# A change to a kernel

A Trainium2 kernel in raw Bass. Each change is traced through the code before it is run; then its result is given, and at the end why.

## The inputs

From the reference program:

~~~python
kernel_name = 'mk_xattn_ffn_d1_seqx_r8_0ba293'
~~~

The reference program's inputs, by name, type and shape:

~~~text
x: float32 [32, 64, 512]
ctx_4096: float32 [32, 64, 512]
L0_xattn_Wq: float32 [64, 64]
L0_xattn_bq: float32 [64]
L0_xattn_Wk: float32 [64, 64]
L0_xattn_bk: float32 [64]
L0_xattn_Wv: float32 [64, 64]
L0_xattn_bv: float32 [64]
L0_xattn_Wo: float32 [64, 64]
L0_xattn_bo: float32 [64]
L0_ffn_gate_w: int32 [512, 1792]
L0_ffn_gate_z: int32 [4, 1792]
L0_ffn_gate_s: float32 [4, 1792]
L0_ffn_up_w: int32 [512, 1792]
L0_ffn_up_z: int32 [4, 1792]
L0_ffn_up_s: float32 [4, 1792]
L0_ffn_down_w: int32 [1792, 512]
L0_ffn_down_z: int32 [14, 512]
L0_ffn_down_s: float32 [14, 512]
~~~

## The kernel

This version passes the check below. Lines that stand in the diff are not repeated here, as marked.

~~~python
from contextlib import ExitStack
import concourse.bass as bass
from concourse import mybir
F32 = mybir.dt.float32
F32R = mybir.dt.float32r
I32 = mybir.dt.int32
ALU = mybir.AluOpType
ACT = mybir.ActivationFunctionType
AX_X = mybir.AxisListType.X
P = 128
EPS = 1e-5
def xattn_ffn(nc, x, ctx, Wq, bq, Wk, bk, Wv, bv, Wo, bo,
              gate_w, gate_z, gate_s, up_w, up_z, up_s, down_w, down_z, down_s, out):
    B, D, L = x.shape
    Lh = 64
    NC = L // P
    NT = B * D // P
    I = gate_w.shape[1]
    NG = L // P
    NI = I // P
    CT = 4
    NCH = NT // CT
    CR = CT * P
    NS = NCH * NI
# ... lines 25 to 40 stand in the diff
        def sb(name, shape, dt=F32, stack=keep):
            return stack.enter_context(nc.sbuf_tensor(name, shape, dt))
        x_sb = sb("x_sb", [P, NT, L])
        wgu = sb("wgu", [P, 2, NG, I], F32R)
# ... lines 45 to 67 stand in the diff
            qT = sb("qT", [P, NC, P], F32, s1)
            kT = sb("kT", [P, NC, P], F32, s1)
            v_sb = sb("v_sb", [P, 2, 2, L], F32, s1)
# ... lines 71 to 85 stand in the diff
        s_w = [sem(f"s_w{i}") for i in range(RING)]
        s_cv = sem("s_cv")
        s_deq = sem("s_deq")
# ... lines 89 to 96 stand in the diff
        s_v = sem("s_v")
        s_qe = sem("s_qe")
        s_ke = sem("s_ke")
        s_ve = sem("s_ve")
        s_s = sem("s_s")
        s_mx = sem("s_mx")
        s_sub = sem("s_sub")
        s_exp = sem("s_exp")
        s_sum = sem("s_sum")
        s_ri = sem("s_ri")
        s_p = sem("s_p")
        s_at = sem("s_at")
        s_ate = sem("s_ate")
# ... lines 110 to 115 stand in the diff
        s_xhi = sem("s_xhi")
# ... lines 117 to 131 stand in the diff
                if n < NS:
                    uses += [("G", n, g), ("U", n, g)]
                if n >= 2:
                    uses.append(("D", n - 2, g))
            if c + 1 < NCH and 6 <= it < 6 + CT:
                uses.append(("X", c + 1, it - 6))
            if 0 < c < NCH and 3 <= it < 3 + CT:
# ... lines 139 to 147 stand in the diff
        for u in uses:
# ... lines 149 to 160 stand in the diff
            def load_x(i):
                a, b = xparts[i]
                sp.dma_start(x_sb[:, a:b, :], xf[:, a:b, :]).then_inc(s_x[i], 16)
            def load_ctx(j):
                if j >= CTXB:
                    sp.wait_ge(s_k, j - CTXB + 1)
                    sp.wait_ge(s_v, 2 * (j - CTXB + 1))
                sp.dma_start(ctx_sb[:, j % CTXB, :], cf[:, j, :]).then_inc(s_ctx[j % CTXB], 16)
            def load_piece(k):
# ... lines 170 to 177 stand in the diff
            load_ctx(1)
            load_x(2)
            load_x(3)
            k = 0
            for j in range(NT):
                if j in (1, 4):
                    load_x(4 + j // 4)
                while k < min(len(pieces), 2 * j + 3):
                    load_piece(k)
# ... lines 187 to 195 stand in the diff
            sp.wait_ge(s_out, 16 * NT)
        @block.gpsimd
        def _(pool):
            pool.memset(ident[:, :], 0.0).then_inc(s_id, 1)
            pool.wait_ge(s_id, 1)
            pool.affine_select(out=ident[:, :], in_=ident[:, :], compare_op=ALU.not_equal, fill=1.0,
# ... lines 202 to 228 stand in the diff
                    pool.tensor_tensor(acc[:, m, 1, 0, :], acc[:, m, 0, 0, :], acc[:, m, 1, 0, :],
                                       ALU.mult).then_inc(s_h, 1)
                if n < NS:
                    for a, kind in enumerate("GU"):
# ... lines 233 to 266 stand in the diff
                    act.wait_ge(s_o, j - 1)
# ... lines 268 to 291 stand in the diff
            def high(n):
                act.wait_ge(s_h, n + 1)
# ... lines 294 to 312 stand in the diff
                    high(n - 1)
                if u == ("U", NS - 1, NG - 1):
                    silu(NS - 1)
                    high(NS - 1)
# ... lines 317 to 329 stand in the diff
                if j >= 1:
                    pe.wait_ge(s_qe, j)
                for b in range(NC):
                    mm = pe.matmul(banks[:, BQ, b * P:(b + 1) * P], xn[:, j % 2, b * P:(b + 1) * P],
                                   wT[:, 0, :], start=True, stop=True)
                mm.then_inc(s_q, 1)
                pe.wait_ge(s_ctx[c], 16 * (j // CTXB + 1))
                for h in range(2):
                    if 2 * j + h > 0:
                        pe.wait_ge(s_ve, 2 * j + h)
                    r = slice(h * D, (h + 1) * D)
                    pe.matmul(banks[:, BV, :], wT[r, 3, :], ctx_sb[r, c, :],
                              start=True, stop=True).then_inc(s_v, 1)
                    if h == 0:
                        if j >= 1:
                            pe.wait_ge(s_ke, j)
                        for b in range(NC):
                            mm = pe.matmul(banks[:, BK, b * P:(b + 1) * P], ctx_sb[:, c, b * P:(b + 1) * P],
                                           wT[:, 1, :], start=True, stop=True)
                        mm.then_inc(s_k, 1)
            def scores(j):
                pe.wait_ge(s_qe, j + 1)
                pe.wait_ge(s_ke, j + 1)
                if j >= 1:
                    pe.wait_ge(s_sub, j)
                for c in range(NC):
                    for h in range(2):
                        r = slice(h * Lh, (h + 1) * Lh)
                        for b in range(2):
                            o = slice(b * D, (b + 1) * D)
                            mm = pe.matmul(banks[o, BS + h, c * D:(c + 1) * D], qT[r, c, o], kT[r, c, o],
                                           start=True, stop=True)
                mm.then_inc(s_s, 1)
            def mix(j):
# ... lines 364 to 369 stand in the diff
                                   start=True, stop=True)
                mm.then_inc(s_at, 1)
            def apply(j):
                pe.wait_ge(s_ate, j + 1)
                pe.wait_ge(s_ve, 2 * j + 2)
                if j >= 1:
                    pe.wait_ge(s_x1, j)
                for c in range(NC):
                    for h in range(2):
                        r = slice(h * Lh, (h + 1) * Lh)
                        for b in range(2):
                            o = slice(b * D, (b + 1) * D)
                            lo = (2 * c + h) * Lh
# ... lines 383 to 411 stand in the diff
                    c, it = divmod(n, NI)
# ... lines 413 to 486 stand in the diff
                for h in range(2):
                    ins = dve.scalar_tensor_tensor(
# ... lines 489 to 537 stand in the diff
                elif kind == "Y":
                    t = n * CT + g
                    dve.tensor_tensor(x_sb[:, t, :], bank, x_sb[:, t, :], ALU.add).then_inc(s_ev, 1)
# ... lines 541 to 547 stand in the diff
                        if g == 2:
                            dve.wait_ge(s_add, 2 * n + a + 1)
                        else:
                            wait_read(dve, (kind, n, g - 1))
                    dve.scalar_tensor_tensor(dst, bank, scale_of(u), dst, ALU.mult, ALU.add).then_inc(s_ev, 1)
_INS = ["x", "ctx_4096", "L0_xattn_Wq", "L0_xattn_bq", "L0_xattn_Wk", "L0_xattn_bk", "L0_xattn_Wv", "L0_xattn_bv",
        "L0_xattn_Wo", "L0_xattn_bo", "L0_ffn_gate_w", "L0_ffn_gate_z", "L0_ffn_gate_s", "L0_ffn_up_w",
        "L0_ffn_up_z", "L0_ffn_up_s", "L0_ffn_down_w", "L0_ffn_down_z", "L0_ffn_down_s"]
def kernel(**inputs):
    import numpy as np
    import concourse.bacc as bacc
    from concourse.bass_utils import run_bass_kernel_spmd
    nc = bacc.Bacc("TRN2", target_bir_lowering=False, num_devices=1)
    arrays, args = {}, []
    for name in _INS:
        a = np.ascontiguousarray(inputs[name])
        arrays[f"in_{name}"] = a
        args.append(nc.dram_tensor(f"in_{name}", a.shape, mybir.dt.from_np(a.dtype), kind="ExternalInput").ap())
    out = nc.dram_tensor("out", arrays["in_x"].shape, F32, kind="ExternalOutput").ap()
    xattn_ffn(nc, *args, out)
    return run_bass_kernel_spmd(nc, [arrays], core_ids=[0]).results[0]["out"]
~~~

## The check

Each version is built for the chip and then run in the instruction-level simulator with its race detector on. The run must end, and the outputs must be finite and agree with the reference within bounds. A version can fail by a data race, a semaphore race, a deadlock, NaN or inf, wrong values, a read of memory that it has not written, or a refusal by the build. The simulator fills memory that was never written with NaN and refuses most reads of bytes that still belong to an earlier tile. The race detector takes semaphore waits and drains, with what follows from them, as order. Queue order serves between TensorE's matmuls and transposes, except in the row-tile case below; on another engine it does not order a compute instruction's write after an earlier compute instruction's read, whatever the distance. It also counts as data races, when nothing orders them, two engines on one PSUM bank and 32-partition quadrant, reads included; two matmuls from different row tiles of one tiling mode into one bank and quadrant; and two Pool instructions in which different Q7 cores both read or both write the same 16 partitions, the cores being counted from each operand's start partition. A wait on an engine's compute instruction covers its earlier compute instructions. Most reads of SBUF or PSUM bytes last written under another tensor's name are refused, padding included.

## Change 1, to the kernel above

~~~diff
--- before.py
+++ after.py
@@ -25,16 +25,21 @@
     SCALE = 1.0 / Lh ** 0.5
     assert 2 * D == P and L == 512 and CR == 512 and down_w.shape == (I, L)
     HALF = I // 2
+    z_gu = nc.dram_tensor("z_gu", [4 * NG, HALF], F32, kind="Internal").ap()
+    z_d = nc.dram_tensor("z_d", [NI, L], F32, kind="Internal").ap()
     pieces = []
-    for m, (w, z) in enumerate(((gate_w, gate_z), (up_w, up_z))):
+    for m, w in enumerate((gate_w, up_w)):
         for g in range(NG):
             for a in range(2):
                 cols = slice(a * HALF, (a + 1) * HALF)
-                pieces.append((w[g * P:(g + 1) * P, cols], z[g:g + 1, cols], HALF, ("gu", m, g, cols)))
+                k = len(pieces)
+                pieces.append((w[g * P:(g + 1) * P, cols], z_gu[k:k + 1, :], HALF, ("gu", m, g, cols)))
+    NGU = len(pieces)
     for g in range(NI):
-        pieces.append((down_w[g * P:(g + 1) * P, :], down_z[g:g + 1, :], L, ("d", 0, g, slice(0, L))))
+        pieces.append((down_w[g * P:(g + 1) * P, :], z_d[g:g + 1, :], L, ("d", 0, g, slice(0, L))))
     RING = 3
-    NSMALL = 2 + 4 + 3 + 10
+    CTXB = 2
+    HELP = [(), (3,)]
     with ExitStack() as keep:
         def sem(name):
             return keep.enter_context(nc.semaphore(name))
@@ -45,23 +50,24 @@
         wd = sb("wd", [P, NI, L], F32R)
         xT = sb("xT", [P, 2, 2, NG, CR], F32R)
         xn2 = sb("xn2", [P, 2, L])
+        wraw = xn2[0:D, 0, 0:4 * D].rearrange("o (m i) -> o m i", m=4)
+        s_raw = xn2[:, 1, 0:2 * P].rearrange("r (a p) -> r a p", a=2)
         ident = sb("ident", [P, P])
-        wraw = sb("wraw", [P, 4, P])
         wT = sb("wT", [P, 4, P])
         bqk = sb("bqk", [P, 2, D])
         bvo = sb("bvo", [P, 2])
-        s_raw = sb("s_raw", [P, 2, P])
         sgu = sb("sgu", [P, 2, NG, NI])
         sd = sb("sd", [P, NI, NC])
+        zf = sb("zf", [32 + NI, HALF])
+        NSL = NT + 4
         st6 = sb("st6", [P, 2, 6])
-        mv = sb("mv", [P, 2, NT, 2])
-        ve = sb("ve", [P, 2, NT])
-        rs = sb("rs", [P, 2, NT])
-        power = sb("power", [P, 1])
+        mv = sb("mv", [P, NSL, 2, 2])
+        ve = sb("ve", [P, NSL, 2])
+        rs = sb("rs", [P, NSL, 2])
+        power = sb("power", [P, 2])
         mx = sb("mx", [P, 2 * NC])
         sm = sb("sm", [P, 2 * NC])
         ri = sb("ri", [P, 2 * NC])
-        CTXB = 2
         with ExitStack() as s1:
             ctx_sb = sb("ctx_sb", [P, CTXB, L], F32, s1)
             xn = sb("xn", [P, 2, L], F32, s1)
@@ -71,15 +77,21 @@
             pe_ = sb("pe_", [P, NC, 2, Lh], F32, s1)
             p_sb = sb("p_sb", [P, NC, 2, Lh], F32, s1)
             aT = sb("aT", [P, NC, P], F32, s1)
-            w_in = sb("w_in", [P, RING, 2, HALF], I32, s1)
+            wq_in = sb("wq_in", [P, RING, HALF], I32, s1)
+            wz_in = sb("wz_in", [P, RING, HALF], F32, s1)
         with ExitStack() as s2:
             acc = sb("acc", [P, 2, 2, 2, CR], F32, s2)
             hr = sb("hr", [P, 2, 2, CR], F32R, s2)
             yT = sb("yT", [P, 2, NC, CR], F32, s2)
+            yadd = sb("yadd", [P, CR], F32, s2)
         banks = keep.enter_context(nc.psum_tensor("banks", [P, 8, 512], F32))
         BQ, BK, BV, BS, BA, BO = 0, 1, 2, 3, 5, 6
-        s_zero = sem("s_zero")
-        s_small = sem("s_small")
+        s_wsm = sem("s_wsm")
+        s_bias = sem("s_bias")
+        s_sc = sem("s_sc")
+        s_z = sem("s_z")
+        s_zc = sem("s_zc")
+        s_zs = sem("s_zs")
         s_id = sem("s_id")
         s_x = [sem(f"s_xin{i}") for i in range(6)]
         s_ctx = [sem(f"s_ctx{i}") for i in range(CTXB)]
@@ -89,8 +101,8 @@
         s_tr = sem("s_tr")
         s_wT = sem("s_wT")
         s_ln = sem("s_ln")
-        s_var = [sem("s_var1"), sem("s_var2")]
-        s_rs = [sem("s_rs1"), sem("s_rs2")]
+        s_var = sem("s_var")
+        s_rs = sem("s_rs")
         s_xn = sem("s_xn")
         s_q = sem("s_q")
         s_k = sem("s_k")
@@ -110,6 +122,9 @@
         s_o = sem("s_o")
         s_x1 = sem("s_x1")
         s_xn2 = sem("s_xn2")
+        s_x0 = sem("s_x0")
+        s_x0hi = sem("s_x0hi")
+        s_x0lo = sem("s_x0lo")
         s_fill = sem("s_fill")
         s_ea = sem("s_ea")
         s_ev = sem("s_ev")
@@ -117,15 +132,16 @@
         s_silu = sem("s_silu")
         s_hi = sem("s_hi")
         s_add = sem("s_add")
+        s_yadd = sem("s_yadd")
         s_h = sem("s_h")
         s_lo = sem("s_lo")
         s_out = sem("s_out")
-        xf = x.rearrange("b d l -> (b d) l").rearrange("(t p) l -> p t l", p=P)
-        cf = ctx.rearrange("b d l -> (b d) l").rearrange("(t p) l -> p t l", p=P)
-        of = out.rearrange("b d l -> (b d) l").rearrange("(t p) l -> p t l", p=P)
+        def tiles(a):
+            return a.rearrange("b d l -> (b d) l").rearrange("(t p) l -> p t l", p=P)
+        xf, cf, of = tiles(x), tiles(ctx), tiles(out)
         xparts = [(0, 1), (1, 2), (2, 4), (4, 8), (8, 12), (12, 16)]
         xpart = {t: i for i, (a, b) in enumerate(xparts) for t in range(a, b)}
-        uses = [("X", 0, t) for t in range(CT)]
+        uses = []
         for n in range(NS + 2):
             c, it = divmod(n, NI)
             for g in range(NG):
@@ -139,9 +155,15 @@
                 uses.append(("Y", c - 1, it - 3))
         uses += [("Y", NCH - 1, t) for t in range(CT)]
         index = {u: i for i, u in enumerate(uses)}
+        EARLY = (BS, BA)
+        X0AT = 6
+        def held(s):
+            return (0 if s < NT else 1), (2 if s >= 4 else 1)
+        def helped(n, g):
+            return n % NI > 0 and g in HELP[n % len(HELP)]
         def reader(u):
             kind, n, g = u
-            if kind in "GU" and g < 2 or kind == "D" and n % NI == 0:
+            if kind in "GU" and g < 2 or kind == "D" and (n % NI == 0 or helped(n, g)):
                 return "scalar"
             return "vector"
         freed, count = {}, {"scalar": 0, "vector": 0}
@@ -149,12 +171,24 @@
             count[reader(u)] += 1
             freed[u] = count[reader(u)]
         read_sem = {"scalar": s_ea, "vector": s_ev}
+        helps = {}
+        for n in range(NS):
+            for g in range(NC):
+                if helped(n, g):
+                    helps[n, g] = len(helps) + 1
         def wait_read(eng, u):
             eng.wait_ge(read_sem[reader(u)], freed[u])
+        def wait_sum(eng, n, g):
+            if (n, g) in helps:
+                eng.wait_ge(s_yadd, helps[n, g])
+            else:
+                wait_read(eng, ("D", n, g))
         def scale_of(u):
             kind, n, g = u
             it = n % NI
             return sd[:, it, g:g + 1] if kind == "D" else sgu[:, "GU".index(kind), g, it:it + 1]
+        def blocks(bank):
+            return banks[:, bank, :].rearrange("p (c r) -> p c r", c=NC)
         block = keep.enter_context(nc.Block())
         @block.sync
         def _(sp):
@@ -170,8 +204,10 @@
                 w, z, n, _ = pieces[k]
                 if k >= RING:
                     sp.wait_ge(s_deq, k - RING + 1)
-                sp.dma_start(w_in[:, k % RING, 0, 0:n], w).then_inc(s_w[k % RING], 16)
-                sp.dma_start(w_in[:, k % RING, 1, 0:n], z.partition_broadcast(P)).then_inc(s_w[k % RING], 16)
+                sp.dma_start(wq_in[:, k % RING, 0:n], w).then_inc(s_w[k % RING], 16)
+                if k == 0:
+                    sp.wait_ge(s_zs, 32)
+                sp.dma_start(wz_in[:, k % RING, 0:n], z.partition_broadcast(P)).then_inc(s_w[k % RING], 16)
             load_x(0)
             load_ctx(0)
             load_x(1)
@@ -187,9 +223,6 @@
                     k += 1
                 if j + CTXB < NT:
                     load_ctx(j + CTXB)
-            while k < len(pieces):
-                load_piece(k)
-                k += 1
             for t in range(NT):
                 wait_read(sp, ("Y", t // CT, t % CT))
                 sp.dma_start(of[:, t, :], x_sb[:, t, :]).then_inc(s_out, 16)
@@ -202,27 +235,26 @@
                                base=0, pattern=[[-1, P]], channel_multiplier=1).then_inc(s_id, 1)
             pool.memset(power[:, :], -0.5).then_inc(s_id, 1)
             pool.wait_ge(s_id, 3)
-            def rstd(m, j):
-                pool.wait_ge(s_var[m], j + 1)
-                pool.tensor_tensor(rs[:, m, j:j + 1], ve[:, m, j:j + 1], power[:, :], ALU.pow).then_inc(s_rs[m], 1)
+            def rstd(s):
+                pool.wait_ge(s_var, s + 1)
+                a, b = held(s)
+                pool.tensor_tensor(rs[:, s, a:b], ve[:, s, a:b], power[:, 0:b - a], ALU.pow).then_inc(s_rs, 1)
             def dequantise(k):
                 _, _, n, (where, m, g, cols) = pieces[k]
                 pool.wait_ge(s_cv, k + 1)
+                pool.wait_ge(s_w[k % RING], 32 * (k // RING + 1))
                 dst = wgu[:, m, g, cols] if where == "gu" else wd[:, g, cols]
-                pool.tensor_tensor(dst, w_in[:, k % RING, 0, 0:n].bitcast(F32), w_in[:, k % RING, 1, 0:n].bitcast(F32),
+                pool.tensor_tensor(dst, wq_in[:, k % RING, 0:n].bitcast(F32), wz_in[:, k % RING, 0:n],
                                    ALU.subtract).then_inc(s_deq, 1)
-            rstd(0, 0)
-            rstd(0, 1)
+            for t in range(3):
+                rstd(t)
             for j in range(NT):
-                if j + 2 < NT:
-                    rstd(0, j + 2)
-                if j >= 1:
-                    rstd(1, j - 1)
                 for k in range(2 * j, min(2 * j + 2, len(pieces))):
                     dequantise(k)
-            rstd(1, NT - 1)
-            for n in range(NS + 1):
-                if n > 0:
+                rstd(j + 3)
+            rstd(NT + 3)
+            for n in range(NS + 2):
+                if 0 < n <= NS:
                     m = (n - 1) % 2
                     pool.wait_ge(s_silu, n)
                     wait_read(pool, ("U", n - 1, NG - 1))
@@ -233,34 +265,44 @@
                         wait_read(pool, (kind, n, 1))
                         pool.tensor_tensor(acc[:, n % 2, a, 0, :], acc[:, n % 2, a, 0, :],
                                            acc[:, n % 2, a, 1, :], ALU.add).then_inc(s_add, 1)
-                if n > 0:
+                for g in range(NC):
+                    if n >= 2 and helped(n - 2, g):
+                        wait_read(pool, ("D", n - 2, g))
+                        wait_sum(pool, n - 3, g)
+                        y = yT[:, (n - 2) // NI % 2, g, :]
+                        pool.tensor_tensor(y, y, yadd[:, :], ALU.add).then_inc(s_yadd, 1)
+                if 0 < n <= NS:
                     pool.wait_ge(s_hi, n)
                     pool.tensor_tensor(hr[:, m, 1, :], acc[:, m, 1, 0, :], hr[:, m, 0, :].bitcast(F32),
                                        ALU.subtract).then_inc(s_lo, 1)
         @block.scalar
         def _(act):
-            small = [(bqk[:, 0, :], bq.rearrange("(a o) -> a o", a=1).partition_broadcast(P)),
-                     (bqk[:, 1, :], bk.rearrange("(a o) -> a o", a=1).partition_broadcast(P))]
-            col = lambda v: v.rearrange("(o a) -> o a", a=1)
+            def load(s, dst, src):
+                act.dma_start(dst, src).then_inc(s, 16)
+            def rows_of(v, p):
+                return v.rearrange("g (t p) -> (g t) p", p=p)
+            load(s_wsm, wraw[:, 0, :], Wq)
+            load(s_wsm, wraw[:, 1, :], Wk)
+            load(s_wsm, wraw[:, 3, :], Wv)
+            load(s_wsm, wraw[:, 2, :], Wo)
+            zi = zf[:, :].bitcast(I32)
+            load(s_z, zi[0:2 * NG, :], rows_of(gate_z, HALF))
+            load(s_z, zi[2 * NG:4 * NG, :], rows_of(up_z, HALF))
+            load(s_z, zi[32:32 + NI, 0:L], down_z)
+            for m, v in enumerate((bq, bk)):
+                load(s_bias, bqk[:, m, :], v.rearrange("(a o) -> a o", a=1).partition_broadcast(P))
             for h in range(2):
-                rows = slice(h * D, (h + 1) * D)
-                small += [(bvo[rows, 0:1], col(bv)), (bvo[rows, 1:2], col(bo))]
-            rows_of = lambda s: s.rearrange("g (t p) -> (g t) p", p=P)
-            small += [(s_raw[0:NG * NI, 0, :], rows_of(gate_s)),
-                      (s_raw[NG * NI:2 * NG * NI, 0, :], rows_of(up_s)),
-                      (s_raw[0:NI * NC, 1, :], rows_of(down_s))]
-            late = []
-            for m, w in enumerate((Wq, Wk, Wo, Wv)):
-                for a in range(2):
-                    for b in range(2):
-                        if a == b or w is Wv:
-                            late.append((wraw[a * D:(a + 1) * D, m, b * D:(b + 1) * D], w))
-            for dst, src in small:
-                act.dma_start(dst, src).then_inc(s_small, 16)
-            act.wait_ge(s_zero, 1)
-            for dst, src in late:
-                act.dma_start(dst, src).then_inc(s_small, 16)
-            assert len(small) + len(late) == NSMALL
+                for m, v in enumerate((bv, bo)):
+                    load(s_bias, bvo[h * D:(h + 1) * D, m:m + 1], v.rearrange("(o a) -> o a", a=1))
+            act.wait_ge(s_z, 48)
+            act.copy(zf[0:4 * NG, :], zi[0:4 * NG, :]).then_inc(s_zc, 1)
+            act.copy(zf[32:32 + NI, 0:L], zi[32:32 + NI, 0:L]).then_inc(s_zc, 1)
+            act.wait_ge(s_zc, 2)
+            load(s_zs, z_gu, zf[0:4 * NG, :])
+            load(s_zs, z_d, zf[32:32 + NI, 0:L])
+            load(s_sc, s_raw[0:NG * NI, 0, :], rows_of(gate_s, P))
+            load(s_sc, s_raw[NG * NI:2 * NG * NI, 0, :], rows_of(up_s, P))
+            load(s_sc, s_raw[0:NI * NC, 1, :], rows_of(down_s, P))
             def take_v(j, b):
                 act.wait_ge(s_v, 2 * j + b + 1)
                 if j >= 2:
@@ -268,24 +310,29 @@
                 act.activation(v_sb[:, j % 2, b, :], banks[:, BV, :], ACT.Identity,
                                bias=bvo[:, 0:1]).then_inc(s_ve, 1)
             def convert(k):
-                n = pieces[k][2]
-                act.wait_ge(s_w[k % RING], 32 * (k // RING + 1))
-                act.copy(w_in[:, k % RING, :, 0:n].bitcast(F32), w_in[:, k % RING, :, 0:n]).then_inc(s_cv, 1)
-            act.wait_ge(s_small, 16 * NSMALL)
+                if k < len(pieces):
+                    n = pieces[k][2]
+                    act.wait_ge(s_w[k % RING], 32 * (k // RING + 1))
+                    act.copy(wq_in[:, k % RING, 0:n].bitcast(F32), wq_in[:, k % RING, 0:n]).then_inc(s_cv, 1)
+            def take_a(j):
+                act.wait_ge(s_at, j + 1)
+                act.copy(aT[:, :, :], blocks(BA)).then_inc(s_ate, 1)
+            act.wait_ge(s_bias, 96)
             take_v(0, 0)
             take_v(0, 1)
             for j in range(NT):
                 act.wait_ge(s_sub, j + 1)
                 act.activation(pe_[:, :, :, :], pe_[:, :, :, :], ACT.Exp, scale=SCALE).then_inc(s_exp, 1)
+                if X0AT <= j < X0AT + CT:
+                    t = j - X0AT
+                    act.wait_ge(s_x0, t + 1)
+                    act.copy(xT[:, 0, 0, :, t * P:(t + 1) * P], blocks(BA)).then_inc(s_x0hi, 1)
+                convert(2 * j)
                 if j + 1 < NT:
                     take_v(j + 1, 0)
+                    convert(2 * j + 1)
                     take_v(j + 1, 1)
-                for k in range(2 * j, min(2 * j + 2, len(pieces))):
-                    convert(k)
-                act.wait_ge(s_at, j + 1)
-                act.copy(aT[:, :, :], banks[:, BA, :].rearrange("p (c o) -> p c o", c=NC)).then_inc(s_ate, 1)
-            act.wait_ge(s_x1, NT)
-            act.wait_ge(s_deq, len(pieces))
+                    take_a(j)
             def silu(n):
                 wait_read(act, ("G", n, NG - 1))
                 act.activation(acc[:, n % 2, 0, 0, :], acc[:, n % 2, 0, 0, :], ACT.Silu).then_inc(s_silu, 1)
@@ -294,19 +341,29 @@
                 if n >= 2:
                     act.wait_ge(s_fill, index[("D", n - 2, NC - 1)] + 1)
                 act.copy(hr[:, n % 2, 0, :], acc[:, n % 2, 1, 0, :]).then_inc(s_hi, 1)
-            for u in uses:
+            for i, u in enumerate(uses):
                 kind, n, g = u
+                if i == EARLY[0]:
+                    take_a(NT - 1)
+                bank = banks[:, i % 8, :]
                 if kind == "X":
-                    act.wait_ge(s_fill, index[u] + 1)
-                    act.copy(xT[:, n % 2, 0, :, g * P:(g + 1) * P],
-                             banks[:, index[u] % 8, :].rearrange("p (g r) -> p g r", g=NG)).then_inc(s_xhi, 1)
+                    act.wait_ge(s_fill, i + 1)
+                    act.copy(xT[:, n % 2, 0, :, g * P:(g + 1) * P], blocks(i % 8)).then_inc(s_xhi, 1)
                 if reader(u) == "scalar":
-                    act.wait_ge(s_fill, index[u] + 1)
-                    if kind == "G" and g == 0 and n >= 2:
-                        act.wait_ge(s_lo, n - 1)
-                    dst = yT[:, n // NI % 2, g, :] if kind == "D" else acc[:, n % 2, "GU".index(kind), g, :]
-                    act.activation(dst, banks[:, index[u] % 8, :], ACT.Copy,
-                                   scale=scale_of(u)).then_inc(s_ea, 1)
+                    act.wait_ge(s_fill, i + 1)
+                    if kind == "D":
+                        if n == 0:
+                            act.wait_ge(s_deq, len(pieces))
+                        dst = yT[:, n // NI % 2, g, :]
+                        if helped(n, g):
+                            dst = yadd[:, :]
+                            if helps[n, g] > 1:
+                                act.wait_ge(s_yadd, helps[n, g] - 1)
+                    else:
+                        dst = acc[:, n % 2, "GU".index(kind), g, :]
+                        if kind == "G" and g == 0 and n >= 2:
+                            act.wait_ge(s_lo, n - 1)
+                    act.activation(dst, bank, ACT.Copy, scale=scale_of(u)).then_inc(s_ea, 1)
                 if kind == "G" and g == 0 and n > 0:
                     silu(n - 1)
                 if kind == "U" and g == 1 and n > 0:
@@ -317,13 +374,20 @@
         @block.tensor
         def _(pe):
             pe.wait_ge(s_id, 2)
-            pe.wait_ge(s_small, 16 * NSMALL)
+            pe.wait_ge(s_wsm, 64)
             for m in range(4):
-                pe.transpose(banks[:, 0, m * P:(m + 1) * P], wraw[:, m, :], ident[:, :])
-            ng, nd = 2 * NG * NI, NI * NC
-            pe.transpose(banks[:, 1, 0:ng], s_raw[0:ng, 0, :], ident[0:ng, 0:ng])
-            pe.transpose(banks[:, 1, ng:ng + nd], s_raw[0:nd, 1, :], ident[0:nd, 0:nd]).then_inc(s_tr, 1)
-            pe.wait_ge(s_wT, 2)
+                for a in range(2):
+                    for b in range(2):
+                        if a == b or m == 3:
+                            mm = pe.matmul(banks[a * D:(a + 1) * D, BS, m * P + b * D:m * P + (b + 1) * D],
+                                           wraw[:, m, :], ident[0:D, 0:D], start=True, stop=True)
+            mm.then_inc(s_tr, 1)
+            def scales():
+                pe.wait_ge(s_sc, 48)
+                pe.wait_ge(s_ate, 1)
+                ng, nd = 2 * NG * NI, NI * NC
+                pe.transpose(banks[:, BA, 0:ng], s_raw[0:ng, 0, :], ident[0:ng, 0:ng])
+                pe.transpose(banks[:, BA, ng:ng + nd], s_raw[0:nd, 1, :], ident[0:nd, 0:nd]).then_inc(s_tr, 1)
             def project(j):
                 c = j % CTXB
                 pe.wait_ge(s_xn, j + 1)
@@ -364,6 +428,10 @@
                 pe.wait_ge(s_p, j + 1)
                 if j >= 1:
                     pe.wait_ge(s_ate, j)
+                if j == 1:
+                    pe.wait_ge(s_wT, 2)
+                if X0AT <= j < X0AT + CT:
+                    pe.wait_ge(s_x0lo, j - X0AT + 1)
                 for c in range(NC):
                     mm = pe.matmul(banks[:, BA, c * P:(c + 1) * P],
                                    p_sb[:, c, :, :].rearrange("p h e -> p (h e)"), wT[:, 2, :],
@@ -383,29 +451,29 @@
                             mm = pe.matmul(banks[o, BO + h, c * Lh:(c + 1) * Lh], aT[r, c, o],
                                            v_sb[r, j % 2, b, lo:lo + Lh], start=True, stop=True)
                 mm.then_inc(s_o, 1)
-            project(0)
-            for j in range(NT):
-                scores(j)
-                if j >= 1:
-                    apply(j - 1)
-                if j + 1 < NT:
-                    project(j + 1)
-                mix(j)
-            apply(NT - 1)
-            pe.wait_ge(s_deq, len(pieces))
-            pe.wait_ge(s_x1, NT)
-            for i, u in enumerate(uses):
-                kind, n, g = u
+            def x0(t):
+                pe.wait_ge(s_ate, t + X0AT)
+                pe.wait_ge(s_xn2, t + 1)
+                for g in range(NG):
+                    mm = pe.transpose(banks[:, BA, g * P:(g + 1) * P], xn2[:, t % 2, g * P:(g + 1) * P], ident[:, :])
+                mm.then_inc(s_x0, 1)
+            last = {BQ: (s_qe, NT), BK: (s_ke, NT), BV: (s_ve, 2 * NT), BS: (s_sub, NT), BS + 1: (s_sub, NT),
+                    BA: (s_ate, NT), BO: (s_x1, NT), BO + 1: (s_x1, NT)}
+            def use(i):
+                kind, n, g = uses[i]
                 bank = banks[:, i % 8, :]
                 if i >= 8:
                     wait_read(pe, uses[i - 8])
+                else:
+                    pe.wait_ge(*last[i])
                 if kind == "X":
                     pe.wait_ge(s_xn2, n * CT + g + 1)
                     for b in range(NG):
                         mm = pe.transpose(bank[:, b * P:(b + 1) * P], xn2[:, g % 2, b * P:(b + 1) * P], ident[:, :])
                 elif kind == "Y":
                     if g == 0:
-                        wait_read(pe, ("D", n * NI + NI - 1, NC - 1))
+                        for b in range(NC):
+                            wait_sum(pe, n * NI + NI - 1, b)
                     for b in range(NC):
                         mm = pe.transpose(bank[:, b * P:(b + 1) * P], yT[:, n % 2, b, g * P:(g + 1) * P], ident[:, :])
                 else:
@@ -413,74 +481,105 @@
                     if kind == "D":
                         if g == 0:
                             pe.wait_ge(s_lo, n + 1)
+                        if n < NI:
+                            pe.wait_ge(s_deq, NGU + it + 1)
                         w = wd[:, it, g * P:(g + 1) * P]
                         parts = [hr[:, n % 2, part, :] for part in range(2)]
                     else:
-                        if kind == "G" and g == 0 and it == 0:
+                        if kind == "G" and g == 0 and it == 0 and c > 0:
                             wait_read(pe, ("X", c, CT - 1))
                         w = wgu[:, "GU".index(kind), g, it * P:(it + 1) * P]
                         parts = [xT[:, c % 2, part, g, :] for part in range(2)]
                     pe.matmul(bank, w, parts[0], start=True, stop=False)
                     mm = pe.matmul(bank, w, parts[1], start=False, stop=True)
                 mm.then_inc(s_fill, 1)
+            pe.wait_ge(s_wT, 1)
+            project(0)
+            for j in range(NT):
+                scores(j)
+                if j >= 1:
+                    apply(j - 1)
+                if j == 1:
+                    scales()
+                if X0AT <= j < X0AT + CT:
+                    x0(j - X0AT)
+                if j + 1 < NT:
+                    project(j + 1)
+                    mix(j)
+            pe.wait_ge(s_deq, NGU)
+            pe.wait_ge(s_x0lo, CT)
+            for i in range(EARLY[0]):
+                use(i)
+            mix(NT - 1)
+            for i in range(EARLY[0], EARLY[1]):
+                use(i)
+            apply(NT - 1)
+            for i in range(EARLY[1], len(uses)):
+                use(i)
         @block.vector
         def _(dve):
             steps = [0]
-            def chain(ins):
+            def small_step(ins):
                 steps[0] += 1
                 ins.then_inc(s_ln, 1)
-                dve.wait_ge(s_ln, steps[0])
-            def statistics(m, j):
-                chain(dve.bn_stats(st6[:, m, :], x_sb[:, j, :]))
-                chain(dve.bn_aggr(mv[:, m, j, :], st6[:, m, :]))
-                dve.tensor_scalar(ve[:, m, j:j + 1], mv[:, m, j, 1:2], EPS, None, ALU.add).then_inc(s_var[m], 1)
-            dve.memset(wraw[:, :, :], 0.0).then_inc(s_zero, 1)
-            def stats1(j):
-                dve.wait_ge(s_x[xpart[j]], 16)
-                statistics(0, j)
+                return steps[0]
+            def stats(m, j):
+                if m == 0:
+                    dve.wait_ge(s_x[xpart[j]], 16)
+                else:
+                    dve.wait_ge(s_x1, j + 1)
+                return m, small_step(dve.bn_stats(st6[:, m, :], x_sb[:, j, :]))
+            def finish(s, found):
+                for m, n in found:
+                    dve.wait_ge(s_ln, n)
+                    n = small_step(dve.bn_aggr(mv[:, s, m, :], st6[:, m, :]))
+                dve.wait_ge(s_ln, n)
+                a, b = held(s)
+                dve.tensor_scalar(ve[:, s, a:b], mv[:, s, a:b, 1], EPS, None, ALU.add).then_inc(s_var, 1)
             def norm1(j):
-                dve.wait_ge(s_rs[0], j + 1)
+                dve.wait_ge(s_rs, j + 1)
                 if j >= 2:
                     dve.wait_ge(s_q, j - 1)
-                dve.tensor_scalar(xn[:, j % 2, :], x_sb[:, j, :], mv[:, 0, j, 0:1], rs[:, 0, j:j + 1],
+                dve.tensor_scalar(xn[:, j % 2, :], x_sb[:, j, :], mv[:, j, 0, 0:1], rs[:, j, 0:1],
                                   ALU.subtract, ALU.mult).then_inc(s_xn, 1)
-            def take(bank, dst, m, src_sem, done, j):
-                dve.wait_ge(src_sem, j + 1)
+            def norm2(t):
+                dve.wait_ge(s_rs, t + 5)
+                if t < 2:
+                    dve.wait_ge(s_tr, 2)
+                elif t < CT + 2:
+                    dve.wait_ge(s_x0, t - 1)
+                else:
+                    dve.wait_ge(s_fill, index[("X", (t - 2) // CT, (t - 2) % CT)] + 1)
+                dve.tensor_scalar(xn2[:, t % 2, :], x_sb[:, t, :], mv[:, t + 4, 1, 0:1], rs[:, t + 4, 1:2],
+                                  ALU.subtract, ALU.mult).then_inc(s_xn2, 1)
+            def take(bank, dst, m, there, done, j):
+                dve.wait_ge(there, j + 1)
                 dve.tensor_tensor(dst[:, :, :].rearrange("p c (b o) -> p (c b) o", b=2),
                                   banks[:, bank, :].rearrange("p (c o) -> p c o", o=D),
                                   bqk[:, m:m + 1, :].to_broadcast([P, 2 * NC, D]), ALU.add).then_inc(done, 1)
             def heads(t):
                 return t[:, :].rearrange("p (h c) -> p h c", h=2)
+            def spread(t):
+                return heads(t).unsqueeze(3).to_broadcast([P, 2, NC, D])
             S = banks[:, BS:BS + 2, 0:NC * D].rearrange("p h (c e) -> p h c e", e=D)
             E = pe_[:, :, :, :].rearrange("p c h e -> p h c e")
             PR = p_sb[:, :, :, :].rearrange("p c h e -> p h c e")
-            def soft1(j):
+            def less_max(j):
                 dve.wait_ge(s_s, j + 1)
                 dve.tensor_reduce(heads(mx), S, AX_X, ALU.max).then_inc(s_mx, 1)
                 dve.wait_ge(s_mx, j + 1)
-                dve.tensor_tensor(E, S, heads(mx).unsqueeze(3).to_broadcast([P, 2, NC, D]),
-                                  ALU.subtract).then_inc(s_sub, 1)
-            def soft2(j):
+                dve.tensor_tensor(E, S, spread(mx), ALU.subtract).then_inc(s_sub, 1)
+            def total(j):
                 dve.wait_ge(s_exp, j + 1)
                 dve.tensor_reduce(heads(sm), E, AX_X, ALU.add).then_inc(s_sum, 1)
+            def invert(j):
                 dve.wait_ge(s_sum, j + 1)
                 dve.reciprocal(ri[:, :], sm[:, :]).then_inc(s_ri, 1)
+            def divide(j):
                 dve.wait_ge(s_ri, j + 1)
                 if j >= 1:
                     dve.wait_ge(s_at, j)
-                dve.tensor_tensor(PR, E, heads(ri).unsqueeze(3).to_broadcast([P, 2, NC, D]),
-                                  ALU.mult).then_inc(s_p, 1)
-            stats1(0)
-            stats1(1)
-            dve.wait_ge(s_tr, 1)
-            dve.tensor_copy(wT[:, :, :], banks[:, 0, :].rearrange("p (m o) -> p m o", m=4)).then_inc(s_wT, 1)
-            ng, nd = 2 * NG * NI, NI * NC
-            dve.tensor_copy(sgu[:, :, :, :].rearrange("p a g t -> p (a g t)"), banks[:, 1, 0:ng])
-            dve.tensor_copy(sd[:, :, :].rearrange("p g c -> p (g c)"), banks[:, 1, ng:ng + nd]).then_inc(s_wT, 1)
-            norm1(0)
-            norm1(1)
-            take(BQ, qT, 0, s_q, s_qe, 0)
-            take(BK, kT, 1, s_k, s_ke, 0)
+                dve.tensor_tensor(PR, E, spread(ri), ALU.mult).then_inc(s_p, 1)
             def residual(j):
                 dve.wait_ge(s_o, j + 1)
                 xv = x_sb[:, j, :].rearrange("p (c h l) -> p h c l", c=NC, h=2)
@@ -489,49 +588,69 @@
                         xv[:, h], banks[:, BO + h, 0:NC * Lh].rearrange("p (c l) -> p c l", c=NC),
                         bvo[:, 1:2], xv[:, h], ALU.add, ALU.add)
                 ins.then_inc(s_x1, 1)
-            def stats2(j):
-                dve.wait_ge(s_x1, j + 1)
-                statistics(1, j)
+            cleared = small_step(dve.memset(wT[:, :, :], 0.0))
+            finish(0, [stats(0, 0)])
+            finish(1, [stats(0, 1)])
+            dve.wait_ge(s_tr, 1)
+            dve.wait_ge(s_ln, cleared)
+            small = blocks(BS)
+            for h in range(2):
+                r = slice(h * D, (h + 1) * D)
+                dve.tensor_copy(wT[r, 0:3, r], small[r, 0:3, r])
+            dve.tensor_copy(wT[:, 3, :], small[:, 3, :]).then_inc(s_wT, 1)
+            norm1(0)
+            norm1(1)
+            finish(2, [stats(0, 2)])
+            dve.wait_ge(s_bias, 96)
+            take(BQ, qT, 0, s_q, s_qe, 0)
+            take(BK, kT, 1, s_k, s_ke, 0)
             for j in range(NT):
-                if j + 2 < NT:
-                    stats1(j + 2)
-                soft1(j)
+                less_max(j)
                 if j >= 1:
                     residual(j - 1)
+                total(j)
                 if j + 1 < NT:
                     take(BQ, qT, 0, s_q, s_qe, j + 1)
-                soft2(j)
+                invert(j)
+                if j == 1:
+                    dve.wait_ge(s_tr, 2)
+                    ng, nd = 2 * NG * NI, NI * NC
+                    dve.tensor_copy(sgu[:, :, :, :].rearrange("p a g t -> p (a g t)"), banks[:, BA, 0:ng])
+                    dve.tensor_copy(sd[:, :, :].rearrange("p g c -> p (g c)"), banks[:, BA, ng:ng + nd]).then_inc(s_wT, 1)
+                if X0AT <= j < X0AT + CT:
+                    t = j - X0AT
+                    dve.wait_ge(s_x0hi, t + 1)
+                    cols = slice(t * P, (t + 1) * P)
+                    dve.tensor_tensor(xT[:, 0, 1, :, cols], blocks(BA),
+                                      xT[:, 0, 0, :, cols].bitcast(F32), ALU.subtract).then_inc(s_x0lo, 1)
+                found = [stats(1, j - 1)] if j >= 1 else []
+                divide(j)
                 if j + 1 < NT:
                     take(BK, kT, 1, s_k, s_ke, j + 1)
-                if j >= 1:
-                    stats2(j - 1)
+                if j + 3 < NT:
+                    found.append(stats(0, j + 3))
+                finish(j + 3, found)
+                if X0AT - 1 <= j < X0AT - 1 + CT:
+                    norm2(j - X0AT + 1)
                 if j + 2 < NT:
                     norm1(j + 2)
             residual(NT - 1)
-            stats2(NT - 1)
-            def norm2(t):
-                dve.wait_ge(s_rs[1], t + 1)
-                if t >= 2:
-                    dve.wait_ge(s_fill, index[("X", (t - 2) // CT, (t - 2) % CT)] + 1)
-                dve.tensor_scalar(xn2[:, t % 2, :], x_sb[:, t, :], mv[:, 1, t, 0:1], rs[:, 1, t:t + 1],
-                                  ALU.subtract, ALU.mult).then_inc(s_xn2, 1)
-            norm2(0)
-            norm2(1)
-            for u in uses:
+            finish(NT + 3, [stats(1, NT - 1)])
+            for i, u in enumerate(uses):
                 kind, n, g = u
+                bank = banks[:, i % 8, :]
                 if kind == "G" and g == 0:
                     c, it = divmod(n, NI)
                     if c + 1 < NCH and it in (4, 5):
                         norm2((c + 1) * CT + it - 4)
                 if reader(u) == "scalar":
                     continue
-                bank = banks[:, index[u] % 8, :]
-                dve.wait_ge(s_fill, index[u] + 1)
+                dve.wait_ge(s_fill, i + 1)
                 if kind == "X":
                     t = n * CT + g
-                    dve.wait_ge(s_xhi, t + 1)
+                    dve.wait_ge(s_xhi, t - CT + 1)
                     cols = slice(g * P, (g + 1) * P)
-                    dve.tensor_tensor(xT[:, n % 2, 1, :, cols], bank.rearrange("p (g r) -> p g r", g=NG),
+                    dve.tensor_tensor(xT[:, n % 2, 1, :, cols], blocks(i % 8),
                                       xT[:, n % 2, 0, :, cols].bitcast(F32), ALU.subtract).then_inc(s_ev, 1)
                     if g < 2:
                         norm2(t + 2)
@@ -541,7 +660,7 @@
                 else:
                     if kind == "D":
                         dst = yT[:, n // NI % 2, g, :]
-                        wait_read(dve, ("D", n - 1, g))
+                        wait_sum(dve, n - 1, g)
                     else:
                         a = "GU".index(kind)
                         dst = acc[:, n % 2, a, 0, :]
~~~

### Trace

1. Hunks in order.
- Setup: zero-points go through DRAM `z_gu`, `z_d`; `NGU`, `CTXB`, `HELP` appear.
- SBUF: `wraw`, `s_raw` become views of `xn2`; `zf`, `yadd`, `wq_in`, `wz_in` are new; `mv`, `ve`, `rs` are re-indexed by slot, `NSL = NT + 4`.
- Semaphores: `s_wsm`, `s_bias`, `s_sc`, `s_z`, `s_zc`, `s_zs`, `s_x0*`, `s_yadd`; `s_var`, `s_rs` merged.
- `uses` loses chunk 0's X; `helped`, `wait_sum`, `blocks` are added.
- SP: `s_zs` wait added, trailing load loop removed.
- Pool: merged rstd, help adds, range `NS + 2`.
- ACT: new loads, z conversion, `take_a`, x0 copies; waits on `s_x1` and all of `s_deq` removed from the front.
- PE: weight matmuls into BS, scales in BA, `x0`, interleaved tail.
- DVE: reordered chain, merged statistics.

2. Sizes. `xparts` ends at 16, so NT=16, NCH=4. X at `6 <= it < 10` needs NI≥10; `ng = 8*NI` ≤ 128 gives NI≤16. Does `convert(2*j + 1)`, now inside `if j + 1 < NT`, lose a piece? At j=15 only `convert(30)` is tried, so 32 pieces (NI=16) would leave `s_cv` short. With NI=16 the old kernel holds x_sb 32, wgu 64, wd 32, xT 32, xn2 4 KiB plus about 7 of small tensors and 50 of s1, about 221 KiB. The Trainium skill's SBUF page gives about 208 KiB usable, so a passing kernel implies NI≤14 and at most 30 pieces. Every k is then converted. The SP loop reaches `2*15+3=33`, so the removed loop had nothing left. HALF≥640, so `zf[.., 0:L]` fits.

3. Space. `zf` adds 4*HALF bytes, `wraw` and `s_raw` give back 3 KiB, the ring is only split, and s2 gains 2 KiB. At NI=12 the peak is about 191 KiB. Growth is small.

4. Zero-points. `s_z` has three DMAs, wait 48. Two copies in place, `s_zc` 2, then two stores, `s_zs` 32, waited by SP before the first z load. Row `m*8+g*2+a` matches `(g t)`. Each ring slot takes 32 per round, waited in full by ACT and Pool; reuse waits `s_deq`. The DMA page asks for exactly this full-count wait before a dependent DMA.

5. Weights. `wraw[:, m, :]` as stationary times `ident[0:D,0:D]` gives the transpose into rows a, columns b. All have K=64 from partition 0, hence one row tile. Blocks off the diagonal for m<3 are never written; are they read? `small[r, 0:3, r]` takes only the diagonal, `wT` is zeroed first, and `wait_ge(s_ln, cleared)` orders the memset. `scores(0)` rewrites BS after `s_qe` 1, later on DVE than these copies.

6. `xn2` aliasing. The views carry the same tensor name. `norm2(0)`, `norm2(1)` wait `s_tr` 2, posted by `scales`, which follows the weight matmuls and `s_sc` 48. For t=2,3,4,5 the wait is `s_x0` 1..4, the reader of the same slot; t=6 waits X(1,0).

7. Statistics. Slot 3: j=0, only norm-1 data, held (0,1). Slot 4: j=1, stats(1,0) and stats(0,4), held (0,2). Slot 16: held (1,2), found only stats(1,12). Slot 19 comes after `residual(15)`. `norm2(t)` reads slot t+4, waits `s_rs` t+5; both agree. `finish` waits the last aggr before `st6` is rewritten.

8. Attention order, j=7. PE: scores(7), apply(6), x0(1), project(8), mix(7). x0(1) waits `s_ate` 7 and `s_xn2` 2, given in DVE j=6. ACT copies after `s_x0` 2; DVE subtracts after `s_x0hi` 2; mix(7) waits `s_x0lo` 2. DVE reaches the subtraction after `take(BQ, 8)`, which needs project(8), after x0 and before mix on PE: no circle. BA is never touched by two engines at once.

9. Is there a cycle through the pieces? ACT j: `convert(2j)`, take_v, `convert(2j+1)`. Piece 2j+1 waits `s_deq` 2j-1, Pool step j-1, whose preceding rstd(j+1) needs finish(j+1), DVE j-2. Its converts are ACT j-1. `load_ctx(j+1)` follows piece 2j, which waits `s_deq` 2j-2, earlier still. It advances.

10. Scales at j=1: transposes into BA after `s_ate` 1; DVE waits `s_tr` 2, posts `s_wT` 2, which mix(1) awaits. ACT reads `sgu` only after `s_fill`, behind that wait on PE.

11. Tail. PE runs uses 0..2, mix(15), 3..4, apply(15), 5 onwards. `last` gives bank 0 `s_qe` 16, bank 2 `s_ve` 32, bank 5 `s_ate` 16, banks 6 and 7 `s_x1` 16. ACT calls `take_a(15)` before use 3, after evacuating 0..2, which PE issued before mix(15). DVE `residual(15)` needs apply(15), after use 4, which needs no evacuation. No deadlock.

12. s1 bytes under s2, with those waits gone. acc[0] covers 0-8 KiB: ctx_sb and xn, last read by project(15), before any `s_fill`. acc[1] covers qT, kT and v slot 0, written after fill 9, past apply(15). hr covers v slot 1, `pe_`, `p_sb`; `s_ate` 16 in apply(15) implies divide(15) and mix(15) ended. yT and yadd cover aT and the ring: ACT's D with n=0 waits `s_deq, len(pieces)`, and later writers follow it through `wait_sum`. Closed.

13. DVE write after read: E is rewritten by less_max(j) after `s_s`, behind `s_ke` j+1, posted by take(BK, j), issued after divide(j-1). `mx` goes through `s_exp`, `sm` and `ri` through `s_ri` and the same chain. All hold.

14. Help. Odd n, g=3: ACT writes `yadd` after the previous `s_yadd`; Pool at step n+2 waits D(n,3) and the sum of n-1, adds, increments. DVE D(n+1,3) waits `s_yadd`, Y waits all four sums. Pool's lo(n+1) after it is needed only in the next group. The last, NS-1, falls at Pool step NS+1, within `range(NS + 2)`. D for n<NI waits `s_deq` NGU+it+1.

15. Counts: `s_bias` 6*16=96, `s_wsm` 64, `s_sc` 48; `s_xhi` now t-CT+1, so X(1,0) waits 1. All agree.

16. No fault stands. The riskiest access is ACT's early writes into acc while attention still runs; `act.wait_ge(s_fill, i + 1)` behind project(15) closes it. The forecast is a pass, the residue being unseen lines and the inferred NI.

Verdict before the run: it passes the check (chance of passing: 83 in 100).

### Result

The version deadlocked.

~~~text
DeadlockException: Deadlock detected!
simulate(): machine quiescent with 21 timeline(s) still parked — deadlock:
  Core 0: PL waits for ACT, ACT waits for PL.
  Core 0: PL is stuck at I-938 (EventSemaphore, just before kernel.py:273): s_ea (Sem148) is 266 and must be >= 267. ACT I-2118 (Activation, kernel.py:366) would add 1, but comes 3 instructions after I-2114, where ACT is stuck; 1 more instruction would add to it.
  Core 0: ACT is stuck at I-2114 (EventSemaphore, just before kernel.py:343): s_h (Sem155) is 55 and must be >= 56. PL I-944 (TensorTensor, kernel.py:261) would add 1, but comes 4 inst
~~~

## Trying a fix

The message, cut after "comes 4 inst", has Pool waiting for `s_ea` 267 and ACT for `s_h` 56. `NS` is therefore 56 and `NI` 14. Scalar reads total 224 for G and U, 16 for first D groups and 28 helped: 268. Only D(53,3), the 267th, and D(55,3) remain. In `uses`, U(55,3) precedes D(53,3), so ACT calls `high(55)` first. Its `s_h` 56 comes from Pool step 56, but Pool step 55 waits in the new help loop for D(53,3). The line `HELP = [(), (3,)]` gave that read to ACT and closed the circle. ACT must evacuate D(53,3) before `high(55)`. Moving that call keeps the helping and Pool's order; the ordinary `high(n - 1)` at U(n,1) already follows D(n-3,3).

~~~diff
--- before.py
+++ after.py
@@ -371,4 +371,5 @@
                 if u == ("U", NS - 1, NG - 1):
                     silu(NS - 1)
+                if u == ("D", NS - 3, NC - 1):
                     high(NS - 1)
         @block.tensor
~~~

ACT now raises `s_ea` to 267, Pool finishes step 55, and step 56 posts `s_h` 56, which frees `high(55)`. D(53,3) needs only its fill and Pool's earlier `s_yadd`; D(54,0) needs `s_lo` 55, also from step 55. No count or space changes, and `high` already waited for the fill of D(53,3). The main risk is a race or wrong value that the deadlock hid. Chance of passing: 87 in 100.

The patched version passed the check.

The pass confirms the circle between Pool's help wait and the early `high(NS - 1)`; the patched version was not run on a chip. The patch cures the fault by order within ACT alone, adding no wait and keeping the helped reads. It gives up only issuing the last high-part copy ahead of the D(53,3) evacuation, whose fill `high` already awaited. `silu(NS - 1)` may stay early: what it waits for needs Pool's step 55 only as far as its adds, which stand before the help wait.

## Why change 1 failed

The rule comes from the code and the message: an engine stopped at a wait issues nothing behind it, so it must not wait there for a step that another engine reaches only after an instruction that stands behind that wait. Before the change D(53,3) went to the vector engine and Pool had no help wait, which protected the same early call. A chip would hang as well; the Trainium skill's debugging page lists unsatisfiable semaphore waits as a cause.

The trace in hindsight. Step 14 stopped short. It followed the help chain through `s_yadd` and `s_lo`, and said rightly that Pool's `lo(n+1)` after the help add "is needed only in the next group". It never asked what ACT needs from Pool's following step while still owing Pool a D read.

In the steady state `high(n - 1)` runs at U(n,1), and Pool's step n posts `s_h` before its own help wait, so the order holds. The last trip was checked for Pool's range only, not for ACT's special case at `("U", NS - 1, NG - 1)`, an unchanged line printed in the kernel listing, outside the hunks of change 1.

Writing out the group n = NS - 1 of `uses` beside Pool's steps NS - 1 and NS shows the circle. It needs only that NS - 3 is odd and not a multiple of NI, which NCH = 4 with any NI above 3 gives, so the bound in step 2 was enough to find it. Step 11's "No deadlock" covered only the attention tail, and step 16's "No fault stands" is false.

To carry over. When a change makes one engine wait on another's per-tile read, recheck every unchanged wait in the opposite direction, above all a special case for the last trip that runs ahead of the regular order.
